# Mamba, quantized attention, LoRA experts, point-cloud local attention, masked linear and FFN

A Trainium2 kernel in Tile, and a series of changes to it. Each change is traced through the code, then its result is given.

The kernel runs a Mamba block, then a point-cloud stage, then a masked linear layer and a feed-forward block. The point-cloud stage has four phases, two layers by two batches; each phase is cut into sets of up to 48 points, and every set is an item that passes through edges, scores, softmax, weighting, `attend`, `back` and `collect` in successive iterations. Work that prepares a phase stands in `plan` as pairs of key and function: the list is sorted by key, and `todo(i)` traces every entry whose key is at most `i`. In that preparation the tensor engine multiplies the centre features in `self.ctr` by a weight, the scalar and vector engines split the product into three BF16 parts in `ct1`, and nine DMAs in `stack` regroup them into `ct` for the matmuls of `attend`. The framework derives the waits between conflicting reads and writes from the order in which they are traced.

## The inputs

The reference program's inputs, by name, type and shape:

~~~text
x: float32 [2, 64, 1024]
ctx_4096: float32 [2, 1024, 1024]
L0_xattn_x1_scale: float32 [1]
L0_xattn_x1_zp: float32 [1]
L0_xattn_x2_scale: float32 [1]
L0_xattn_x2_zp: float32 [1]
L0_attn_in_proj_w: float32 [18560, 1024]
L0_attn_conv_w: float32 [10240, 1, 4]
L0_attn_conv_b: float32 [10240]
L0_attn_dt_bias: float32 [128]
L0_attn_A_log: float32 [128]
L0_attn_D: float32 [128]
L0_attn_norm_w: float32 [8192]
L0_attn_out_proj_w: float32 [1024, 8192]
L0_ffn_base_W: float32 [1024, 1024]
L0_ffn_router_W: float32 [8, 1024]
L0_ffn_lora_A: float32 [8, 1024, 16]
L0_ffn_lora_B: float32 [8, 16, 1024]
L1_xattn_W_lin1: float32 [128, 512]
L1_xattn_b_lin1: float32 [128]
L1_xattn_W_lin2: float32 [128, 512]
L1_xattn_b_lin2: float32 [128]
L1_xattn_W_conv1: float32 [64, 128]
L1_xattn_W_conv2: float32 [128, 128]
L1_xattn_W_conv3: float32 [64, 256]
L1_attn_weight: float32 [1024, 1024]
L1_attn_mask: int32 [1024, 1024]
L1_ffn_w12: float32 [2048, 1024]
L1_ffn_b12: float32 [2048]
L1_ffn_w3: float32 [1024, 1024]
L1_ffn_b3: float32 [1024]
~~~

## The kernel

This version passes the check below. Parts that the changes do not touch are left out, as marked.

~~~python
from contextlib import ExitStack
from itertools import chain
import numpy as np
import concourse.bass as bass
import concourse.tile as tile
from concourse import mybir
from concourse._compat import with_exitstack
F32 = mybir.dt.float32
F16 = mybir.dt.float16
BF16 = mybir.dt.bfloat16
I32 = mybir.dt.int32
AF = mybir.ActivationFunctionType
ALU = mybir.AluOpType
AX = mybir.AxisListType
PSUM = bass.MemoryType.PSUM
DRAM = bass.MemoryType.DRAM
P = 128
D = 1024
KC = D // P
NB = 2
S = 64
EPS = 1e-5
ROUND = 12582912.0
DIN = 8192
G = 8
NCHUNK = 145
CPG = 8
HPG = 16
NP = 1024
K = 10
NM = 4
TP = 3
QP = 4 * TP
SG = 48
NBK = SG // TP
LPAD = 8
NPP = 1032
CP = 36
CU = 3
NCU = -(-NPP // (CP * CU))
ENGINES = {mybir.EngineType.PE, mybir.EngineType.DVE, mybir.EngineType.Activation, mybir.EngineType.Pool}
WITH_SP = ENGINES | {mybir.EngineType.SP}
PERM1 = (2, 0, 3, 1)
PERM2 = (1, 3, 0, 2)
NEG = -1.0e30
C_ID, C_U, C_C, C_B32, C_MASK, C_IDX, C_REV = 0, 128, 256, 384, 512, 544, 552
C_W = 560
# ... lines 48 to 61 left out
def spread():
    c = np.zeros((3, CP, CP // QP, P), np.float32)
    for q in range(CP // QP):
        for r in range(P):
            if r % 32 < TP * K:
                c[:, QP * q + TP * (r // 32) + (r % 32) // K, q, r] = 1.0
    return c.reshape(3 * CP, CP // QP, P)
def shifted(t, extra, dims):
    return bass.AP(t.tensor, t.offset + extra, [list(t.ap[0])] + [list(d) for d in dims])
class Kernel:
    def __init__(self, ctx, tc, a, out):
        self.ctx, self.tc, self.nc, self.a, self.out = ctx, tc, tc.nc, a, out
        self.n = 0
    def nm(self, s):
        self.n += 1
        return f"{s}_{self.n}"
    def t(self, pool, shape, dt=F32, tag=None, bufs=None):
        kw = {} if bufs is None else {"bufs": bufs}
        return pool.tile(shape, dt, tag=tag, name=self.nm(tag), **kw)
    def consts(self):
        nc = self.nc
        self.cpool = self.ctx.enter_context(self.tc.tile_pool(name="consts", bufs=1))
# ... lines 84 to 102 left out
    def stats(self, pool, src):
        nc = self.nc
        p = src.shape[0]
        n = (src.shape[1] + 511) // 512
        st = self.t(pool, [P, n, 6], tag="ln_st")
        for j in range(n):
            nc.vector.bn_stats(st[:p, j, :], src[:, 512 * j:512 * (j + 1)])
        return self.rstd(pool, st[:p], p)
    def rstd(self, pool, st, p=P):
        nc = self.nc
        mv = self.t(pool, [P, 2], tag="ln_mv")
        nc.vector.bn_aggr(mv[:p], st)
        sd = self.t(pool, [P, 1], tag="ln_sd")
        nc.scalar.activation(sd[:p], mv[:p, 1:2], AF.Sqrt, bias=self.eps[:p], scale=1.0)
        r = self.t(pool, [P, 1], tag="ln_r")
        nc.vector.reciprocal(r[:p], sd[:p])
        return mv[:, 0:1], r
# ... lines 120 to 123 left out
        def guess():
            nc.vector.bn_aggr(mv, st)
            ts(t, mv[:, 1:2], EPS, None, ALU.add)
            nc.vector.tensor_scalar(ti, t.bitcast(I32), 1, None, ALU.logical_shift_right)
            ts(yi, ti, -1.0, float(0x5F3759DF), ALU.mult, ALU.add)
            nc.vector.tensor_copy(y, yi.bitcast(F32))
        def newton():
            u = self.t(pool, [P, 1], tag="nw_u")[:p]
            for _ in range(3):
                nc.vector.scalar_tensor_tensor(u, y, t, y, ALU.mult, ALU.mult)
                ts(u, u, -0.5, 1.5, ALU.mult, ALU.add)
                nc.vector.tensor_tensor(y, y, u, ALU.mult)
# ... lines 136 to 150 left out
    def filled(self, pt, n):
        for _ in range(n):
            self.nc.tensor.matmul(pt[:, 0:256], self.ident, self.cst[:, 0:256], start=True, stop=True)
# ... lines 154 to 165 left out
    def quant_attention(self, sb, wp, op, gp, rp, ps, pout, ppy):
# ... lines 167 to 170 left out
        def fetch(j):
            c = self.t(op, [P, 4, D], tag="ow") if j < 2 else self.t(wp, [P, 4, D], tag="w")
            for k in range(2):
                r = 512 * (j % 2) + 256 * k
                nc.sync.dma_start(c[:, 2 * k:2 * k + 2, :], a["ctx_4096"][j // 2, r:r + 256, :].rearrange("(k p) n -> p k n", p=P))
            halves.append(c)
        for j in range(4):
            fetch(j)
# ... lines 179 to 190 left out
        def scaled(v, which):
            nc.scalar.activation(v, v, AF.Identity, bias=sc[:, 2 * which + 1:2 * which + 2], scale=inv[:, 2 * which:2 * which + 1])
        def rounded(dst, v):
            nc.vector.tensor_scalar(v, v, ROUND, ROUND, ALU.add, ALU.max)
            nc.vector.tensor_scalar(dst, v, ROUND + 255.0, ROUND + 128.0, ALU.min, ALU.subtract)
# ... lines 196 to 201 left out
        def product(dst, b, kp, cq):
            r = slice(S * b, S * (b + 1))
            for k2 in range(2):
                kc = 2 * kp + k2
                for n in range(2):
                    nc.tensor.matmul(dst[r, n, :], ones16 if dst is pc else hT[:, kc, r], cq[:, k2, 512 * n:512 * (n + 1)],
                                     start=(kc == 0), stop=(kc == KC - 1))
# ... lines 209 to 211 left out
        for i in range(2 * 4):
# ... lines 213 to 224 left out
            product(pc, b, kp, cq)
            waiting.append((po, b, kp, cq))
            if i >= 1:
                while waiting:
# ... lines 229 to 243 left out
        def update(q, c):
            nc.vector.scalar_tensor_tensor(self.x[:, c], po[:, q, :], s12, self.x[:, c], ALU.mult, ALU.add)
# ... lines 246 to 261 left out
    def mamba(self):
        nc, tc, a = self.nc, self.tc, self.a
        with ExitStack() as es:
            pool = lambda n, b, **k: es.enter_context(tc.tile_pool(name=n, bufs=b, **k))
# ... lines 266 to 286 left out
            def side(n):
                for _ in range(n):
                    next(pieces, None)
            def settle():
                while late:
                    late.pop(0)()
            def project(first, n):
                w = self.t(wp, [P, 4, KC, P], tag="w")
                nc.sync.dma_start(w[:, :n], a["in_proj_w"][:, first:first + n])
                pt = self.t(pin, [P, 4, P], tag="pin")
                for c in range(n):
                    for kc in range(KC):
                        nc.tensor.matmul(pt[:, c, :], w[:, c, kc, :], hT[:, kc, :], start=(kc == 0), stop=(kc == KC - 1))
                return pt
            def conv(dst, pt, cc):
# ... lines 302 to 307 left out
                for c in range(4):
                    rv = raw[:, c, :].rearrange("p (b s) -> p b s", b=NB)
                    pv = pre[:, c, :].rearrange("p (b s) -> p b s", b=NB)
                    for s in range(1, 4):
                        nc.vector.scalar_tensor_tensor(pv[:, :, s:], rv[:, :, :S - s], convw[:, cc + c, 3 - s:4 - s], pv[:, :, s:], ALU.mult, ALU.add)
                late.append(lambda: nc.scalar.activation(dst, pre, AF.Silu))
            dtp = self.dtp
            pt = project(0, 1)
# ... lines 316 to 377 left out
            def mixed(g, st):
                py = st["py"] = self.t(ppy, [P, NB, CPG, S], tag="py")
                for c in range(CPG):
                    for b in range(NB):
                        r = slice(S * b, S * b + S)
                        for o in range(2):
                            nc.tensor.matmul(py[64 * o:64 * o + 64, b, c, :], st["xs"][r, c, 64 * o:64 * o + 64], st["mt"][r, 2 * c + o, :],
                                             start=True, stop=True, skip_group_check=True)
# ... lines 386 to 401 left out
            def rms(g, st):
                pv = self.t(ps, [P, 1], tag="misc")
                nc.tensor.matmul(pv, st["s2"], self.ones[:, 0:1], start=True, stop=True)
                sd = self.t(gp, [P, 1], tag="sd")
                nc.scalar.activation(sd, pv, AF.Sqrt, bias=self.eps, scale=1.0 / (CPG * P))
                st["rs"] = self.t(gp, [P, 1], tag="rs")
                nc.vector.reciprocal(st["rs"], sd)
# ... lines 409 to 420 left out
            def accumulate(g, st):
                pf = st["po"].rearrange("p a b -> p (a b)")
                if g == 0:
                    nc.vector.tensor_scalar(acc, pf, st["rs"], None, ALU.mult)
                else:
                    nc.vector.scalar_tensor_tensor(acc, pf, st["rs"], acc, ALU.mult, ALU.add)
            prev = None
            for g in range(G):
                cs, h0 = grp(g)
                st = dict(xc=self.t(gp, [P, CPG, P], tag="xc"), sg=self.t(gp, [P, CPG, P], tag="sg"), rl=[])
                for q in range(2):
                    rl = self.t(hp, [P, 8, S], tag="rl")
                    nc.gpsimd.tensor_tensor(rl, cm.unsqueeze(1).to_broadcast([P, 8, S]),
                                            dtT[:, 1, h0 + 8 * q:h0 + 8 * q + 8].unsqueeze(2).to_broadcast([P, 8, S]), ALU.mult)
                    st["rl"].append(rl)
                for q in range(2):
                    pt = project(17 + 16 * g + 4 * q, 4)
# ... lines 438 to 478 left out
            def update(q, c):
                nc.vector.scalar_tensor_tensor(self.x[:, c], prev["pq"][q], prev["rs"], self.x[:, c], ALU.mult, ALU.add)
# ... lines 481 to 490 left out
        def base(n, kcs):
            for kc in kcs:
                nc.tensor.matmul(po[n], hT[:, kc, :], self.w_base[n][:, kc, :], start=(kc == 0), stop=False)
        def lora(n):
            nc.tensor.matmul(po[n], midT, self.w_lb[:, 512 * n:512 * n + 512], start=False, stop=True)
# ... lines 496 to 504 left out
        def first_max(v, tag):
            m, oh, k = small(1, tag + "m"), small(8, tag + "o"), small(1, tag + "k")
            nc.vector.tensor_reduce(m, v, AX.X, ALU.max)
            nc.vector.scalar_tensor_tensor(oh, v, m, rev, ALU.is_equal, ALU.mult)
            nc.vector.tensor_reduce(k, oh, AX.X, ALU.max)
            nc.vector.tensor_scalar(oh, oh, k, None, ALU.is_equal)
            return m, oh
# ... lines 512 to 542 left out
    def point_ranks(self, sb, rp, ps, other):
        nc, a = self.nc, self.a
        self.place = self.t(self.cpool, [P, NB, NM, KC], I32, tag="place")
        V = nc.vector
# ... lines 547 to 556 left out
        def split(v, tag):
            h, l = col(tag + "h"), col(tag + "l")
            V.tensor_scalar(h, v, 4097.0, None, ALU.mult)
            V.tensor_tensor(l, h, v, ALU.subtract)
            V.tensor_tensor(h, h, l, ALU.subtract)
            V.tensor_tensor(l, v, h, ALU.subtract)
            return h, l
# ... lines 564 to 585 left out
        X = self.t(sb, [P, 3, 2, 2, NB, KC], I32, tag="X")
# ... lines 587 to 590 left out
        X = X.rearrange("p j k v b c -> p j k (v b c)")
        W = 2 * NB * KC
        ts = lambda o, i, s1, op, s2=None, op2=None: V.tensor_scalar(o, i, s1, s2, op, op2) if op2 else V.tensor_scalar(o, i, s1, None, op)
        tt = V.tensor_tensor
        AND, OR, XOR, SHL, SHR, SAR = (ALU.bitwise_and, ALU.bitwise_or, ALU.bitwise_xor, ALU.logical_shift_left,
                                       ALU.logical_shift_right, ALU.arith_shift_right)
        V.tensor_copy(X[:, :, 1, :], X[:, :, 0, :])
        H = [X[:, j, 1, :] for j in range(3)]
        iw = lambda tag: self.t(sb, [P, W], I32, tag=tag)
        m, d, u, w = iw("hm"), iw("hd"), iw("hu"), iw("hw")
        for k in range(9, 0, -1):
            low = (1 << k) - 1
            yield
            for i in range(3):
                ts(m, H[i], 31 - k, SHL, 31, SAR)
                if i == 0:
                    ts(u, m, low, AND)
                    tt(H[0], H[0], u, XOR)
                else:
                    tt(d, H[0], H[i], XOR)
                    tt(u, d, m, OR)
                    tt(w, u, m, XOR)
                    ts(u, u, low, AND)
                    ts(w, w, low, AND)
                    tt(H[0], H[0], u, XOR)
                    tt(H[i], H[i], w, XOR)
        yield
        tt(H[1], H[1], H[0], XOR)
        tt(H[2], H[2], H[1], XOR)
        ts(d, H[2], 1, SHR)
        for s in (1, 2, 4, 8):
            ts(u, d, s, SHR)
            tt(d, d, u, XOR)
        for i in range(3):
            tt(H[i], H[i], d, XOR)
        yield
        Y = self.t(sb, [P, 3, 2 * W], I32, tag="Y")
        XX = X.rearrange("p j k w -> p j (k w)")
        for s, mask in ((16, 0x030000FF), (8, 0x0300F00F), (4, 0x030C30C3), (2, 0x09249249)):
            ts(Y, XX, s, SHL)
            tt(Y, Y, XX, OR)
            ts(XX, Y, mask, AND)
        key = self.t(sb, [P, 2 * W], I32, tag="key")
        ts(key, XX[:, 0, :], 2, SHL)
        ts(Y[:, 0, :], XX[:, 1, :], 1, SHL)
        tt(key, key, Y[:, 0, :], OR)
        tt(key, key, XX[:, 2, :], OR)
        yield
        hl_i = self.t(sb, [P, 2, 2 * W], I32, tag="hl_i")
        ts(hl_i[:, 0, :], key, 10, SHR)
        ts(hl_i[:, 1, :], key, 1023, AND, 10, SHL)
        idx = self.t(sb, [P, KC], I32, tag="idx")
        V.tensor_copy(idx, self.cst[:, C_IDX:C_IDX + KC])
        lo3 = hl_i[:, 1, :].rearrange("p (w c) -> p w c", c=KC)
        tt(lo3, lo3, idx.unsqueeze(1).to_broadcast([P, 2 * W // KC, KC]), OR)
        hl = self.t(sb, [P, 2, 2 * W], tag="hl")
        V.tensor_copy(hl, hl_i)
        V.tensor_scalar(hl[:, 0, :], hl[:, 0, :], 1048576.0, None, ALU.mult)
        yield
        yield
        pk = self.t(ps, [P, P], tag="misc")
        nc.tensor.transpose(pk, hl.rearrange("p a w -> p (a w)"), self.ident)
        hlT = self.t(sb, [P, P], tag="hlT")
        V.tensor_copy(hlT, pk)
        rows = self.t(self.dram, [2, NM, NB, NP], tag="rows")
        yield
        nc.scalar.dma_start(rows.rearrange("a m b (c p) -> (a m b c) p", p=P), hlT)
        neg = self.t(sb, [P, 2 * W], tag="neg")
        V.tensor_scalar(neg, hl[:, 1, :], -1.0, None, ALU.mult)
        tables, loaded = [], []
        def fetch(mm, b):
            hi_r, lo_r = self.t(rp, [P, NP], tag="hi_r"), self.t(rp, [P, NP], tag="lo_r")
            nc.scalar.dma_start(hi_r, rows[0, mm, b, :].partition_broadcast(P))
            nc.scalar.dma_start(lo_r, rows[1, mm, b, :].partition_broadcast(P))
            loaded.append((hi_r, lo_r))
        def scatter(k, c):
            g, rank, place = tables[k]
            nc.gpsimd.indirect_dma_start(out=place[:, :], out_offset=bass.IndirectOffsetOnAxis(ap=rank[:, c:c + 1], axis=0),
                                         in_=self.cst[:, C_IDX + c:C_IDX + c + 1], in_offset=None)
        order = [(mm, b) for mm in range(NM) for b in range(NB)]
        yield
        fetch(*order[0])
        yield
        for j, (mm, b) in enumerate(order):
            hi_r, lo_r = loaded.pop(0)
            sums = self.t(sb, [P, KC], tag="sums", bufs=2)
            for c in range(KC):
                yield
                if c == 2 and j + 1 < len(order):
                    fetch(*order[j + 1])
                cc = (mm * NB + b) * KC + c
                df = self.t(rp, [P, NP], tag="df")
                V.scalar_tensor_tensor(df, hi_r, hl[:, 0, cc:cc + 1], lo_r, ALU.subtract, ALU.add)
                nc.scalar.activation(df, df, AF.Sign, bias=neg[:, cc:cc + 1], scale=1.0, accum_out=sums[:, c:c + 1])
                if j >= 4:
                    scatter(c % 4, 2 * (j - 4) + c // 4)
            rank = self.t(sb, [P, KC], I32, tag="rank", bufs=8)
            V.tensor_scalar(rank, sums, -0.5, 0.5 * (NP - 1), ALU.mult, ALU.add)
            tables.append((b * NM + mm, rank, self.t(self.dram, [NP, 1], tag=f"place{b}{mm}")))
        for k in range(4 * KC):
            if k % 3 == 0:
                yield
                next(other, None)
            scatter(4 + k % 4, k // 4)
        yield
        for _ in other:
            yield
        pl = self.t(sb, [NB * NM * KC, P], tag="hlT")
        def fetch_places(pl=pl, tables=tables):
            for g, rank, place in tables:
                nc.sync.dma_start(pl[KC * g:KC * g + KC, :], place.rearrange("(g p) a -> g (p a)", p=P))
        def turn_places(ps, pl=pl):
            pt = self.t(ps, [P, NB * NM * KC], tag="misc")
            nc.tensor.transpose(pt, pl, self.ident[0:64, 0:64])
            V.tensor_copy(self.place.rearrange("p b m c -> p (b m c)"), pt)
        self.fetch_places, self.turn_places = fetch_places, turn_places
    def fused_weights(self, layer, rp, gp, pin):
        nc, a = self.nc, self.a
        o = 64 * layer
        buf = self.t(rp, [P, NP], tag="lo_r")
        wl, wc, wv = buf[:, 0:2 * P].rearrange("p (h n) -> p h n", h=2), buf[:, 2 * P:2 * P + 260].rearrange("p (m c) -> p m c", m=NM), buf[:, 520:520 + o]
        nc.vector.memset(wc[:, :, 64:65], 0.0)
        nc.sync.dma_start(wl, a[f"W_lin{layer}_n"])
        nc.sync.dma_start(wc[:, :, 0:64], a[f"W_lin{layer}_c"])
        nc.sync.dma_start(wc[:, 0, 64:65], a[f"b_lin{layer}"].unsqueeze(1))
        nc.sync.dma_start(wv, a[f"W_conv{layer}"])
        return self.fused_pieces(layer, wl, wc, wv, gp, pin)
    def fused_pieces(self, layer, wl, wc, wv, gp, pin):
        nc, o = self.nc, 64 * layer
        wz, wctr = self.gw[layer]
        pt = self.t(pin, [P, 512], tag="pin")
        pz = pt[:, 0:2 * o].rearrange("p (h n) -> p h n", h=2)
        for hp in range(2):
            nc.tensor.matmul(pz[:, hp, :], wl[:, hp, :], wv, start=True, stop=True)
        for m in range(NM):
            nc.tensor.matmul(pt[:65, 2 * o:3 * o], wc[:, m, :], wv, start=(m == 0), stop=(m == NM - 1))
        yield
        rest = self.t(gp, [P, 2, o], tag="cpre")
        nc.vector.tensor_copy(rest, pz)
        for j in range(3):
            nc.vector.tensor_copy(wz[j], rest)
            if j < 2:
                nc.vector.tensor_tensor(rest, rest, wz[j], ALU.subtract)
        nc.vector.tensor_copy(wctr, pt[:65, 2 * o:3 * o])
        yield
    def neighbours(self, ph, perm, start):
        nc, ps, layer, b = self.nc, self.g_ps, ph["layer"], ph["b"]
        o = 64 * layer
        plan = []
        def begin():
            f = ph["f"] = ph["f"] if layer == 1 else ph["first"]["out"]
            if start:
                fT = self.t(self.g_feat, [P, KC, 64], tag="fT", bufs=1)
                pt = self.t(ps, [P, KC, 64], tag="misc")
                for c in range(KC):
                    nc.tensor.transpose(pt[:, c, :], f[:, c * P:(c + 1) * P], self.ident[0:64, 0:64])
                ph["fT"] = fT, pt
        def begin1():
            f = ph["f"]
            if start:
                fT, pt = ph.pop("fT")
                nc.vector.tensor_copy(fT, pt)
                ph["src"] = self.t(self.g_dram, [NP, 64], tag=f"src{layer}{b}")
                nc.sync.dma_start(ph["src"].rearrange("(c p) f -> p c f", p=P), fT)
                ph["rows"] = self.t(self.g_dram, [64, NP], tag=f"rows{layer}{b}")
                nc.sync.dma_start(ph["rows"], f)
            ph["cen"], ph["win"] = self.cen[ph["k"] % 2], self.win[ph["k"] % 2]
            if not start:
                for q in range(2):
                    for hp in range(2):
                        pt = self.t(ps, [P, 512], tag="misc")
                        nc.tensor.matmul(pt, self.own[:, P * hp:P * hp + P], ph["f"][:, 512 * q:512 * q + 512], start=True, stop=True)
                        (nc.vector.tensor_copy if hp else nc.scalar.copy)(ph["cen"][:, hp, 512 * q:512 * q + 512], pt)
                return
            rows = ph["rows"]
            rv = rows.rearrange("(hp h c) n -> h c hp n", hp=2, h=2)
            for r in range(8):
                nc.sync.dma_start(ph["cen"][16 * r:16 * r + 16, :, :NP], rv[r // 4])
        def begin2():
            half = ph["half"] = self.t(self.g_feat, [64, NP], F16, tag="half", bufs=1)
            nc.scalar.copy(half, ph["f"])
            ph["ct1"] = self.t(self.g_feat, [CP * CU, NCU, 3, o], BF16, tag="ct1", bufs=1)
        def begin3():
            nc.scalar.copy(self.ctr[0:64, :NP], ph["half"])
        plan += [(start - 15, begin), (start - 14.5, begin1), (start - 14, begin2), (start - 13, begin3)]
        def centre(c0, n):
            w = CP * CU
            def work():
                pt = self.t(ps, [P, 8 // layer, o], tag="misc")
                for c in range(n):
                    nc.tensor.matmul(pt[:w, c, :], self.ctr[:, (c0 + c) * w:(c0 + c) * w + w], self.gw[layer][1], start=True, stop=True)
                ph["pt"] = pt
            def first():
                nc.scalar.copy(ph["ct1"][:, c0:c0 + n, 0, :], ph["pt"][:w, :n])
            def rest():
                pt, ct = ph["pt"], ph["ct1"]
                rest = ph["rest"] = self.t(self.g_feat, [w, 8 // layer, o], tag="crest", bufs=1)
                nc.vector.tensor_tensor(rest[:, :n], pt[:w, :n], ct[:, c0:c0 + n, 0, :], ALU.subtract)
            def second():
                nc.scalar.copy(ph["ct1"][:, c0:c0 + n, 1, :], ph["rest"][:, :n])
            def third():
                ct, rest = ph["ct1"], ph["rest"]
                nc.vector.tensor_tensor(ct[:, c0:c0 + n, 2, :], rest[:, :n], ct[:, c0:c0 + n, 1, :], ALU.subtract)
            return [work, first, rest, second, third]
        for j, c0 in enumerate(range(0, NCU, 8 // layer)):
            for k, w in enumerate(centre(c0, min(8 // layer, NCU - c0))):
                plan.append((start - 12 + 2 * j + k / 2 if start else -3.9 + 0.2 * j + 0.04 * k, w))
        def stack():
            ct = ph["ct"] = self.t(self.g_feat, [3 * CP, NCU, CU, o], BF16, tag="ct", bufs=2)
            for j in range(3):
                for u in range(CU):
                    nc.sync.dma_start(ct[CP * j:CP * j + CP, :, u, :], ph["ct1"][CP * u:CP * u + CP, :, j, :])
        plan.append((start - 5.5 if start else -1, stack))
        def gather(c, m):
            def work():
                if m == 0:
                    ph[c] = self.t(self.g_feat, [P, NM, 64], tag="sl", bufs=3)
                k = self.place[:, b, perm[m], c:c + 1]
                nc.gpsimd.indirect_dma_start(out=ph[c][:, m, :], out_offset=None, in_=ph["src"][:, :],
                                             in_offset=bass.IndirectOffsetOnAxis(ap=k, axis=0))
            return work
        def place(c):
            def rows():
                pm = ph["pm"] = self.t(self.g_feat, [P, 4, NM, 16], tag="pm", bufs=2)
                nc.scalar.copy(pm, ph[c].rearrange("p m (h f) -> p h m f", h=4))
            def turn():
                pm, pt = ph["pm"], self.t(ps, [P, 2, P], tag="misc")
                for hp in range(2):
                    nc.tensor.transpose(pt[:, hp, :], pm[:, 2 * hp:2 * hp + 2].rearrange("p h m f -> p (h m f)"), self.ident)
                ph["placed"] = pt
            def put():
                win = ph["win"].rearrange("p n a -> p a n")
                nc.scalar.copy(win[:, :, LPAD + P * c:LPAD + P * c + P], ph["placed"])
                if c == 0:
                    head = ph["head"] = self.t(self.g_feat, [P, 2, 2 * TP, K], tag="head", bufs=1)
                    nc.scalar.copy(head, win[:, :, LPAD:LPAD + K].unsqueeze(2).to_broadcast([P, 2, 2 * TP, K]))
                    for i in range(4):
                        nc.scalar.copy(head[:, :, i, i + 6:], win[:, :, LPAD + i + 5:LPAD + i + 6].to_broadcast([P, 2, K - 6 - i]))
                if c == KC - 1:
                    e = LPAD + NP
                    nc.scalar.copy(win[:, :, e:e + 4], win[:, :, e - 1:e].to_broadcast([P, 2, 4]))
            return rows, turn, put
        lead = 8 if start else 7
        for c in range(KC):
            for m in range(NM):
                g = NM * c + m
                t = start - lead + g * 2 // 3
                plan.append((t - (0.25 if g % 3 == 1 else 0.5) * (t >= 0), gather(c, m)))
            later = 0.5 * (g % 3 == 1)
            for k, w in zip((0.5 + later, 1 + later, 1.5 + later) if start or c > 1 else (1, 1, 1) if c == 0 else (2, 2, 2.5), place(c)):
                plan.append((t + k, w))
        return sorted(plan, key=lambda x: x[0])
    def edges(self, it):
        nc, x, win, cen, i0, nb = self.nc, it["x"], it["ph"]["win"], it["ph"]["cen"], it["i0"], it["nb"]
        xv = x[:, :, 0:nb, 0:TP * K].rearrange("p a r (n k) -> p a r n k", k=K)
        r0 = 0 if i0 else 2
        i1 = i0 + TP * r0
        over = shifted(win, 2 * (LPAD + i1 - 5), [[1, 2], [2 * TP, nb - r0], [2, TP], [2, K]])
        mid = shifted(cen, i1, [[NPP, 2], [TP, nb - r0], [1, TP], [0, K]])
        nc.gpsimd.tensor_tensor(xv[:, :, r0:nb], over, mid, ALU.subtract)
        if r0:
            over = it["ph"]["head"].rearrange("p a (r n) k -> p a r n k", n=TP)
            mid = shifted(cen, 0, [[NPP, 2], [TP, r0], [1, TP], [0, K]])
            nc.gpsimd.tensor_tensor(xv[:, :, 0:r0], over, mid, ALU.subtract)
    def apart(self, it, h2):
        nc, nb = self.nc, it["nb"]
        r = slice(64 * h2, 64 * h2 + 64)
        dst, src = it["xz"][r, :, 0:nb, h2, :], it["x"][r, :, 0:nb, :]
        if h2 and (it["layer"] == 2 or it["first"] and it["b"] == 0):
            nc.vector.tensor_copy(dst, src)
        else:
            nc.scalar.copy(dst, src)
    def scores(self, it):
        nc, x, xz, nb = self.nc, it["x"], it["xz"], it["nb"]
        sc = it["sc"] = self.t(self.g_pa, [P, NBK, 32], tag="sc")[:, 0:nb]
        nc.tensor.matmul(sc, self.ident16, self.mask16.unsqueeze(1).to_broadcast([P, nb, 32]), start=True, stop=False, skip_group_check=True)
        for k in range(nb):
            for hp in range(2):
                nc.tensor.matmul(sc[64 * hp:64 * hp + 64, k, :], xz[:, hp, k].rearrange("p a j -> p (a j)"), x[:, hp, k, :], start=False, stop=(it["layer"] == 2), skip_group_check=True)
    def maxima(self, it):
        nc, nb, sc = self.nc, it["nb"], it["sc"]
        mx = it["mx"] = self.t(self.g_a, [P, NBK], BF16, tag="mx")[:, 0:nb]
        nc.vector.tensor_reduce(mx, sc, AX.X, ALU.max)
        e = it["e"] = self.t(self.g_a, [P, NBK, 32], tag="e")[:, 0:nb]
        if it["layer"] == 2:
            nc.vector.tensor_tensor(e, sc, mx.unsqueeze(2).to_broadcast([P, nb, 32]), ALU.subtract)
    def exponentials(self, it):
        nc, nb, e = self.nc, it["nb"], it["e"]
        if it["layer"] == 1:
            nc.tensor.matmul(it["sc"], self.nident16, it["mx"].unsqueeze(2).to_broadcast([P, nb, 32]), start=False, stop=True, skip_group_check=True)
        nc.scalar.activation(e, it["sc"] if it["layer"] == 1 else e, AF.Exp, scale=0.125)
    def normalize(self, it):
        nc, nb, e = self.nc, it["nb"], it["e"]
        z = self.t(self.g_a, [P, NBK], tag="z")[:, 0:nb]
        nc.vector.tensor_reduce(z, e, AX.X, ALU.add)
        nc.vector.reciprocal(z, z)
        nc.gpsimd.tensor_tensor(e, e, z.unsqueeze(2).to_broadcast([P, nb, 32]), ALU.mult)
    def turn(self, it):
        at = it["at"] = self.t(self.g_a, [P, NBK, 32], tag="at")[:, 0:it["nb"]]
        self.nc.vector.transpose(at.rearrange("p b j -> p (b j)"), it["e"].rearrange("p b j -> p (b j)"))
    def weighted(self, it):
        nc, xz, nb, layer = self.nc, it["xz"], it["nb"], it["layer"]
        wz, _ = self.gw[layer]
        if layer == 1:
            u = self.t(self.g_a, [P, 2, NBK, 32], tag="u", bufs=2)
            it["u"] = u.rearrange("p a b o -> p b a o")
            for ob in range(2):
                pu = self.t(self.g_ps, [P, NBK, 32], tag="misc")[:, 0:nb]
                for j in range(3):
                    for h in range(4):
                        nc.tensor.matmul(pu[32 * h:32 * h + 32], wz[:, j, h // 2, h % 2, 32 * ob:32 * ob + 32], it["x"][:, h // 2, 0:nb, :],
                                         start=(j == 0), stop=(j == 2), skip_group_check=True)
                it["pu"].append((u[:, ob, 0:nb], pu))
            return
        u = it["u"] = self.t(self.g_a, [P, NBK, 64 * layer], tag="u", bufs=2)
        kb = 8 // layer
        for k0 in range(0, nb, kb):
            pu = self.t(self.g_ps, [P, kb, 64 * layer], tag="misc")
            for k in range(kb):
                for j in range(3):
                    for hp in range(2):
                        nc.tensor.matmul(pu[64 * hp:64 * hp + 64, k, :], xz[:, hp, k0 + k].rearrange("p a j -> p (a j)"), wz[j][:, hp, :],
                                         start=(j == 0), stop=(j == 2), skip_group_check=True)
            nc.scalar.copy(u[:, k0:k0 + kb], pu)
    def turn_u(self, it):
        for u, pu in it["pu"]:
            self.nc.vector.transpose(u.rearrange("p b j -> p (b j)"), pu.rearrange("p b j -> p (b j)"))
    def attend(self, it):
        nc, o, i0 = self.nc, 64 * it["layer"], it["i0"]
        nq = it["nb"] // 4
        op = self.t(self.g_po, [P, 4, o], tag="op")
        ct = it["ph"]["ct"].rearrange("p a b o -> p (a b) o")
        for q in range(nq):
            c, e = divmod(i0 // QP + q, CP // QP)
            nc.tensor.matmul(op[:, q, :], self.spread[:, e, :], ct[:, c, :], start=(q == 0), stop=False, skip_group_check=True)
        for q in range(nq):
            for r in range(4):
                nc.tensor.matmul(op[32 * r:32 * r + 32, q, :], it["at"][:, 4 * q + r, :], it["u"][:, 4 * q + r, :], start=False, stop=True, skip_group_check=True)
        oT = it["oT"] = self.t(self.g_a, [P, 4, o], tag="oT")
        nc.scalar.copy(oT[:, :nq], op[:, :nq])
    def back(self, it):
        nc, o, nq = self.nc, 64 * it["layer"], it["nb"] // 4
        w = P // o
        pt = it["pt"] = self.t(self.g_pt, [P, 4, 4, 32], tag="pt")
        for q in range(nq // w):
            nc.tensor.transpose(pt[:, q].rearrange("p b i -> p (b i)"), it["oT"][:, w * q:w * q + w, :].rearrange("p a o -> p (a o)"), self.ident)
    def collect(self, it):
        nc, o, pt, n = self.nc, 64 * it["layer"], it["pt"], it["n"]
        nq = it["nb"] // 4
        w = P // o
        st, hm, s = it["st"], it["hm"], it["s"]
        if n == SG:
            v = pt[:, :nq // w].rearrange("p q b i -> p (q b) i")[:, :, 0:TP * K]
            nc.vector.bn_stats(st[:, s, :], v)
            g0 = it["i0"] // QP // w
            nc.vector.tensor_reduce(hm[:, g0:g0 + nq // w, :].rearrange("p g (b t) -> p (g b) t", t=TP), v.rearrange("p b (t k) -> p b t k", k=K), AX.X, ALU.max)
        else:
            for a in range(w):
                r, g0 = slice(o * a, o * a + o), it["i0"] // QP // w
                left = n if w == 1 else min(QP, n - QP * a)
                pts = [(q, k, min(TP, left - QP * q - TP * k)) for q in range(nq // w) for k in range(4) if left - QP * q - TP * k > 0]
                full = [p for p in pts if p[2] == TP]
                v = pt[r].rearrange("p q b i -> p (q b) i")
                nf = len(full)
                nc.vector.bn_stats(st[r, s, :], v[:, 0:nf, 0:TP * K])
                hv = hm[r, g0:g0 + nq // w, :].rearrange("p g n -> p (g n)")
                nc.vector.tensor_reduce(hv[:, 0:TP * nf].rearrange("p (b t) -> p b t", t=TP), v[:, 0:nf, 0:TP * K].rearrange("p b (t k) -> p b t k", k=K), AX.X, ALU.max)
                if nf < len(pts):
                    m = pts[nf][2]
                    nc.vector.bn_stats(st[r, s + 1, :], v[:, nf, 0:m * K])
                    nc.vector.tensor_reduce(hv[:, TP * nf:TP * nf + m], v[:, nf, 0:m * K].rearrange("p (t k) -> p t k", k=K), AX.X, ALU.max)
        it.clear()
    def norm_lrelu(self, dst, src, mean, r):
        nc = self.nc
        nc.vector.tensor_scalar(dst, src, mean, r, ALU.subtract, ALU.mult)
        nc.vector.scalar_tensor_tensor(dst, dst, 0.2, dst, ALU.mult, ALU.max)
    def finish(self, ph):
        nc = self.nc
        hm, st, ns = ph["hm"], ph["st"], len(ph["sets"])
        if ph["layer"] == 2:
            f = hm.rearrange("p g n -> p (g n)")[:, :NP]
            if ph["b"] == NB - 1:
                mean, r = self.rstd(self.g_hm, st)
                nc.vector.tensor_scalar(f, f, mean, r, ALU.subtract, ALU.mult)
                return self.lrelu(f, ph)
            mean, r, guess, newton = self.rstd_v(self.g_hm, st, P)
            return [guess, newton, lambda: nc.vector.tensor_scalar(f, f, mean, r, ALU.subtract, ALU.mult), lambda: self.lrelu(f, ph)]
        lo, hi = slice(0, 64), slice(64, P)
# ... lines 979 to 985 left out
        def measure():
            nc.vector.tensor_copy(sa[:, 0:ns, :], st[lo, 0:ns, :])
            nc.vector.tensor_copy(sa[:, ns:, :], st[hi, :, :])
            guess()
        def steps():
            newton()
            nc.vector.tensor_scalar(off, mean, r, -1.0, ALU.mult, ALU.mult)
        def even():
            for v, n in ((fv[:, 0:ng, 0, :], ng), (fv[:, ng, 0, :], None)):
                nc.scalar.activation(v, hm[lo, 0:n, :] if n else hm[lo, ng, :], AF.Identity, bias=off, scale=r)
        def odd():
            nc.scalar.activation(fv[:, 0:ng, 1, :], hm[hi, 0:ng, :], AF.Identity, bias=off, scale=r)
            nc.scalar.activation(fv[:, ng, 1, 0:left - QP], hm[hi, ng, 0:left - QP], AF.Identity, bias=off, scale=r)
        def both():
            even()
            odd()
        return [measure, steps, both, lambda: self.lrelu(f[:, 0:NP], ph)]
    def lrelu(self, f, ph):
        self.nc.vector.scalar_tensor_tensor(f, f, 0.2, f, ALU.mult, ALU.max)
        ph["out"] = f
    def point_cloud(self):
        nc, tc, a = self.nc, self.tc, self.a
        with ExitStack() as es:
            pool = lambda n, b, **k: (self.ctx if k.get("space") is PSUM else es).enter_context(tc.tile_pool(name=n, bufs=b, **k))
# ... lines 1010 to 1055 left out
            for layer in (1, 2):
                for b in range(NB):
                    ph = dict(layer=layer, b=b, sets=sets, k=len(phases))
                    ph["st"] = self.t(self.g_hm, [P, len(sets) + 1, 6], tag="st", bufs=2)
                    ph["hm"] = self.t(self.g_hm, [P, 43, QP] if layer == 1 else [P, 86, QP], tag=f"hm{layer}", bufs=2)
                    phases.append(ph)
                    for s, (i0, n) in enumerate(sets):
                        items.append(dict(ph=ph, layer=layer, b=b, s=s, i0=i0, n=n, nb=-(-n // (2 * QP)) * 8, st=ph["st"], hm=ph["hm"], first=(s == 0), last=(s == len(sets) - 1)))
            ns, last = len(sets), len(items)
            for b in range(NB):
                phases[b]["f"] = f0[b]
                phases[2 + b]["first"] = phases[b]
            phases[0].update(src=src)
            plan = [e for p, ph in enumerate(phases) for e in self.neighbours(ph, PERM1 if p < 2 else PERM2, ns * p)]
            plan.append((2, lambda: nc.scalar.copy(f0[1], feats[64:P])))
            plan += [(3 * ns + 2 - KC + j + 9 * (j >= KC), w) for j, w in enumerate(self.masked_weight())]
            plan = sorted(plan, key=lambda e: e[0])
            at = lambda i: items[i] if 0 <= i < last else None
            def todo(i):
                while plan and plan[0][0] <= i:
                    plan.pop(0)[1]()
            todo(-3)
            self.filled(self.t(self.g_pt, [P, 512], tag="pt"), 6)
# ... lines 1079 to 1091 left out
            def edge(i):
                it = at(i)
                if it:
                    it["pu"] = []
                    it["x"], it["xz"] = x16[i % len(x16)], xz[i % len(xz)]
                    self.edges(it)
            def iteration(i):
# ... lines 1099 to 1105 left out
                if at(i - 4):
# ... lines 1107 to 1109 left out
                    if end:
                        work = self.finish(ph)
                        if work:
                            plan.extend((i + k, w) for k, w in enumerate(work))
                            plan.sort(key=lambda e: e[0])
                if at(i - 1):
                    self.exponentials(at(i - 1))
# ... lines 1117 to 1135 left out
            def part(q, r, w, v, start=False, stop=False):
                nc.tensor.matmul(po[q][r, :], w, v[:, 512 * q:512 * q + 512], start=start, stop=stop, skip_group_check=True)
# ... lines 1138 to 1170 left out
    def mask_blocks(self, rp, ps):
# ... lines 1172 to 1175 left out
        def fetch(kc):
            mk = self.t(rp, [P, D], I32, tag="df")
            nc.scalar.dma_start(mk, a["L1_attn_mask"][:, kc, :])
            masks.append(mk)
        fetch(0)
        yield
# ... lines 1182 to 1192 left out
        def mask(kc):
            def work():
                w = self.w_attn[:, kc, :].rearrange("p (n j) -> p n j", j=32)
                nc.gpsimd.tensor_tensor(w, w, self.on[:, 32 * kc:32 * kc + 32].unsqueeze(2).to_broadcast([P, 32, 32]), ALU.mult)
            return work
        def load(kc):
            return lambda: nc.sync.dma_start(self.w_attn[:, kc, :], a["L1_attn_weight"][:, kc, :])
        return [load(kc) for kc in range(KC)] + [mask(kc) for kc in range(KC)]
    def biased(self, j):
        self.nc.tensor.matmul(self.p12[j], self.ident[0:4, j:j + 1].to_broadcast([4, P]), self.bias, start=True, stop=False)
    def masked_linear_and_ffn(self):
        nc, tc, a = self.nc, self.tc, self.a
        with ExitStack() as es:
            sb = es.enter_context(tc.tile_pool(name="l_sb", bufs=1))
# ... lines 1207 to 1213 left out
            def product(po, hT, w, n, kcs, biased):
                for kc in kcs:
                    nc.tensor.matmul(po, hT[kc // 4][:, kc % 4, :], half(w[:, kc, :], n), start=(kc == 0 and not biased), stop=(kc == KC - 1))
# ... lines 1217 to 1226 left out
            def normed(st):
                mean, r = self.rstd(sb, st)
                h = self.t(sb, [P, D], tag="h")
                hT = []
                for n in range(2):
                    nc.vector.tensor_scalar(half(h, n), half(self.x, n), mean, r, ALU.subtract, ALU.mult)
                for n in range(2):
                    hT.append(turn(h, n))
                return hT
            p12, po = self.p12, self.lo
# ... lines 1237 to 1257 left out
            for n in range(2):
                product(po[n], aT, w_3, n, range(4), False)
            aT.append(turn(act, 1))
            for n in range(2):
                product(po[n], aT, w_3, n, range(4, KC), False)
# ... lines 1263 to 1265 left out
    def run(self):
        self.consts()
        self.dram = self.ctx.enter_context(self.tc.tile_pool(name="k_dram", bufs=1, space=DRAM))
        self.mamba()
        with self.tc.tile_pool(name="g_win", bufs=2) as self.g_win:
            self.point_cloud()
            self.masked_linear_and_ffn()
@with_exitstack
def tile_kernel(ctx: ExitStack, tc: tile.TileContext, a, out):
    Kernel(ctx, tc, a, out).run()
def laid_out(inp):
# ... lines 1277 to 1286 left out
    r["norm_w"] = ch(f["L0_attn_norm_w"])
    r["dt_params"] = np.stack([f["L0_attn_dt_bias"], f["L0_attn_A_log"]], axis=1)
    r["D"] = f["L0_attn_D"]
    r["out_proj_w"] = f["L0_attn_out_proj_w"].T.reshape(64, P, D).transpose(1, 0, 2)
# ... lines 1291 to 1306 left out
def kernel(**inputs):
# ... lines 1308 to 1311 left out
    args = {k: nc.dram_tensor(f"in_{k}", v.shape, mybir.dt.from_np(v.dtype), kind="ExternalInput").ap() for k, v in arrays.items()}
    out = nc.dram_tensor("out_0", (NB, S, D), F32, kind="ExternalOutput").ap()
# ... lines 1314 to 1318 left out
~~~

## The check

Each version is built for the chip and then run in the instruction-level simulator with its race detector on. The run must end, and the outputs must be finite and agree with the reference within bounds. A version can fail by a data race (a PSUM bank conflict among them), a semaphore race, a deadlock, NaN or inf, wrong values, a read of memory that it has not written, or a refusal by the build. The simulator fills memory that was never written with NaN and refuses most reads of bytes that still belong to an earlier tile. Tile gives a tile its slot at its first write; tiles of one tag take their slots in the order in which the code first writes them, while other ready work may be reordered; a deadlock over slots is found when the kernel is built.

## Change 1, to the kernel above

~~~diff
--- before.py
+++ after.py
@@ -772,7 +772,7 @@
             ph["ct1"] = self.t(self.g_feat, [CP * CU, NCU, 3, o], BF16, tag="ct1", bufs=1)
         def begin3():
             nc.scalar.copy(self.ctr[0:64, :NP], ph["half"])
-        plan += [(start - 15, begin), (start - 14.5, begin1), (start - 14, begin2), (start - 13, begin3)]
+        plan += [(start - 15, begin), (start - 14.5, begin1), (start - 14 if start else -2, begin2), (start - 13 if start else -1.5, begin3)]
         def centre(c0, n):
             w = CP * CU
             def work():
@@ -794,13 +794,13 @@
             return [work, first, rest, second, third]
         for j, c0 in enumerate(range(0, NCU, 8 // layer)):
             for k, w in enumerate(centre(c0, min(8 // layer, NCU - c0))):
-                plan.append((start - 12 + 2 * j + k / 2 if start else -3.9 + 0.2 * j + 0.04 * k, w))
+                plan.append((start - 12 + 2 * j + k / 2 if start else ((-1, -0.5, -0.5, 0, 0), (0, 0.5, 0.5, 1, 1))[j][k], w))
         def stack():
             ct = ph["ct"] = self.t(self.g_feat, [3 * CP, NCU, CU, o], BF16, tag="ct", bufs=2)
             for j in range(3):
                 for u in range(CU):
                     nc.sync.dma_start(ct[CP * j:CP * j + CP, :, u, :], ph["ct1"][CP * u:CP * u + CP, :, j, :])
-        plan.append((start - 5.5 if start else -1, stack))
+        plan.append((start - 5.5 if start else 1, stack))
         def gather(c, m):
             def work():
                 if m == 0:
~~~

For the phase with `start` 0, this change gives `begin2`, `begin3`, the five `centre` steps of both blocks, and `stack` later keys in `plan`, ending with `stack` at 1. Two things are to be checked: whether `stack` is traced after every write to `ct1`, including the last `third` at its own key, and whether `ph["ct"]` is filled before the first item's `attend` reads it.

`NCU` is `-(-1032 // 108)`, which is 10, and layer 1 takes 8 columns a block, so there are two blocks. `begin2` at -2 makes `ct1` and `begin3` at -1.5 fills `self.ctr`. Block 0 then has keys -1, -0.5, -0.5, 0, 0 and block 1 has 0, 0.5, 0.5, 1, 1.

Python's sort is stable, and `neighbours` appends block 0, block 1, then `stack`. At key 0 block 0's `second` and `third` precede block 1's `work`, which replaces `ph["pt"]`. At key 1 the order is `second`, `third`, `stack`. Columns 0:8 and 8:10 of all three parts are written before the nine DMAs read them.

Keys count iterations, as `plan.extend((i + k, w)` shows, so `stack` is due at step 1. `self.exponentials(at(i - 1))` takes item 0 in `iteration(1)`. `attend` reads `it["at"]`, which `turn` makes after `normalize` has scaled the `e` written there. With `turn` and `attend` still ahead of item 0, `ct` is filled first.

Verdict: it passes the check.

Result: the version passed the check.

## Change 2, on top of change 1

~~~diff
--- before.py
+++ after.py
@@ -772,7 +772,7 @@
             ph["ct1"] = self.t(self.g_feat, [CP * CU, NCU, 3, o], BF16, tag="ct1", bufs=1)
         def begin3():
             nc.scalar.copy(self.ctr[0:64, :NP], ph["half"])
-        plan += [(start - 15, begin), (start - 14.5, begin1), (start - 14 if start else -2, begin2), (start - 13 if start else -1.5, begin3)]
+        plan += [(start - 15, begin), (start - 14.5, begin1), (start - 14, begin2), (start - 13, begin3)]
         def centre(c0, n):
             w = CP * CU
             def work():
~~~

This change restores the keys `start - 14` and `start - 13` for `begin2` and `begin3` in every phase, while the first phase's `centre` steps and `stack` keep their keys around 0. Two things are to be checked: whether `self.ctr` holds the first phase's `half` until both `work` calls read it, and whether `ct1` is allocated before `first` and complete before `stack`.

`begin3` of the first phase now runs at -13 and copies `half`, written at -14, into `self.ctr[0:64, :NP]`. The two `work` calls read `self.ctr` at keys -1 and 0. The next writer is `begin3` of the second phase, at `ns - 13`. `nb` is bounded by `NBK`, 16, so a set has at most 48 points, and 1024 points need at least 22 sets. That key is 9 or more, so both `work` calls read the first phase's features.

`begin2` calls `self.t` for `ct1` at -14. The slot is given at the first write, `first` of block 0 at -0.5. Block 0 ends with `second` and `third` at 0, ahead of block 1's `work` in the stable sort, and block 1 ends with `second` and `third` at 1.

`stack`, also at 1, is appended after both blocks, so it stays behind `third`. All 10 columns of the three parts are then written. The second phase's first write to its `ct1` is at `ns - 11.5`, at least 10.5, long after `stack`.

Verdict: it passes the check.

Result: the version passed the check.

## Change 3, on top of change 1

~~~diff
--- before.py
+++ after.py
@@ -800,7 +800,7 @@
             for j in range(3):
                 for u in range(CU):
                     nc.sync.dma_start(ct[CP * j:CP * j + CP, :, u, :], ph["ct1"][CP * u:CP * u + CP, :, j, :])
-        plan.append((start - 5.5 if start else 1, stack))
+        plan.append((start - 5.5 if start else -1, stack))
         def gather(c, m):
             def work():
                 if m == 0:
~~~

This change moves the first phase's `stack` from key 1 to key -1, leaving the `centre` steps at their keys from -1 to 1. Two things are to be checked: whether `ph["ct"]` is filled before the first `attend` reads it, and whether every part of `ct1` that the DMAs in `stack` read has been written by `first`, `second` and `third` when `stack` is traced.

`stack` assigns `ph["ct"]` at key -1. `attend` of item 0 needs `it["at"]`, which `turn` makes from `e`, and `e` is written by `self.exponentials(at(i - 1))` in `iteration(1)`. Key -1 is earlier than that step, so `ph["ct"]` exists and its DMAs are traced before the first `attend`.

For `ct1` the sorted order of the first phase is: `begin2` at -2, which calls `self.t` for `ct1` and writes nothing into it; `begin3` at -1.5; block 0's `work` at -1; `stack` at -1; then `first` and `rest` at -0.5. The sort is stable and `stack` is appended after `work`, so they keep that order at the shared key. `work` writes only the PSUM tile in `ph["pt"]`.

The writers of `ct1` are `first`, `second` and `third`, with keys from -0.5 to 1. When the nine DMAs of `stack` are traced, none of the six writes has been. No read-after-write edge can exist, so the DMAs read `ct1` while its bytes are unwritten and still belong to an earlier tile.

Verdict: it reads memory that it has not written, or goes out of bounds.

Result: the version read memory that it had not written, or went out of bounds.

~~~text
RuntimeError: Attempt to read data for sbuf tensor ct1_590_4072 (id: 455) accessed memory that's potentially conflicting with
  - w_502_3698 (line 80, id: 388)
~~~

## Change 4, to the kernel above

~~~diff
--- before.py
+++ after.py
@@ -800,7 +800,7 @@
             for j in range(3):
                 for u in range(CU):
                     nc.sync.dma_start(ct[CP * j:CP * j + CP, :, u, :], ph["ct1"][CP * u:CP * u + CP, :, j, :])
-        plan.append((start - 5.5 if start else -1, stack))
+        plan.append((start - 5.5 if start else 0.9, stack))
         def gather(c, m):
             def work():
                 if m == 0:
~~~

This change moves the first phase's `stack` from key -1 to key 0.9 and leaves the `centre` steps at their keys below -3. Two things are to be checked: whether `ph["ct"]` is set and loaded before `attend` of the first item reads it, and whether `ct1`, with `bufs=1`, still holds the first phase's three parts when the DMAs in `stack` read them.

Keys count iterations: `finish`'s work is added with `plan.extend((i + k, w)`, and `todo(i)` pops every key up to `i`. Key 0.9 is therefore due by step 1. In `iteration(0)` `at(i - 1)` is `None`; `self.exponentials(at(i - 1))` first takes item 0 in `iteration(1)`. `attend` reads `it["at"]` and `it["u"]`, and `at` needs `normalize` and `turn` after that call. `turn` and `attend` are still ahead of item 0 when `stack` is traced, so `ph["ct"]` is set and its nine DMAs are traced before the matmuls that read it.

The two `centre` blocks run at -3.9 to -3.74 and at -3.7 to -3.54. `first`, `second` and `third` of both write columns 0:8 and 8:10 of all three parts, so `ct1` is complete long before 0.9.

The next tile of tag `ct1` belongs to the second phase, whose `first` has key `ns - 11.5`. With at most 48 points in a set, `ns` is at least 22, so that write is at 10.5 or later. The single slot still holds the first phase's parts at 0.9.

Verdict: it passes the check.

Result: the version passed the check.

## Change 5, to the kernel above

~~~diff
--- before.py
+++ after.py
@@ -794,7 +794,7 @@
             return [work, first, rest, second, third]
         for j, c0 in enumerate(range(0, NCU, 8 // layer)):
             for k, w in enumerate(centre(c0, min(8 // layer, NCU - c0))):
-                plan.append((start - 12 + 2 * j + k / 2 if start else -3.9 + 0.2 * j + 0.04 * k, w))
+                plan.append((start - 12 + 2 * j + k / 2 if start else ((-1, -0.5, -0.5, 0, 0), (0, 0.5, 0.5, 1, 1))[j][k], w))
         def stack():
             ct = ph["ct"] = self.t(self.g_feat, [3 * CP, NCU, CU, o], BF16, tag="ct", bufs=2)
             for j in range(3):
~~~

This change moves the first phase's `centre` steps from keys below -3 to keys from -1 to 1, with `begin2`, `begin3` and `stack` left where they are. Two things are to be checked: whether all of `ct1` is written before the DMAs in `stack` read it, and whether each block's steps use their own `ph["pt"]` and `ph["rest"]` before the other block replaces them.

`begin2` at -14 calls `self.t` for `ct1` and writes nothing into it. The only writers are `first`, `second` and `third`. Block 0 now has `work` at -1, `first` and `rest` at -0.5, `second` and `third` at 0; block 1 has its steps at 0, 0.5, 0.5, 1 and 1. `stack` keeps `start - 5.5 if start else -1`, which is -1 here.

In the stable sort block 0's `work` comes just before `stack` at -1, since it is appended earlier, and every write to `ct1` comes after it. `work` fills only `ph["pt"]`. The nine DMAs of `stack` are thus traced with zero of the six writes before them, so no wait can order them behind a producer.

The blocks themselves stay apart: block 0's `third` at 0 precedes block 1's `work` at 0 by append order, and block 1 replaces `ph["rest"]` at 0.5. That does not help the DMAs, which read `ct1` while its bytes are unwritten and still belong to an earlier tile.

Verdict: it reads memory that it has not written, or goes out of bounds.

Result: the version read memory that it had not written, or went out of bounds.

~~~text
RuntimeError: Attempt to read data for sbuf tensor ct1_579_4009 (id: 446) accessed memory that's potentially conflicting with
  - w_502_3698 (line 80, id: 388)
~~~

## Change 6, on top of change 2

~~~diff
--- before.py
+++ after.py
@@ -794,7 +794,7 @@
             return [work, first, rest, second, third]
         for j, c0 in enumerate(range(0, NCU, 8 // layer)):
             for k, w in enumerate(centre(c0, min(8 // layer, NCU - c0))):
-                plan.append((start - 12 + 2 * j + k / 2 if start else ((-1, -0.5, -0.5, 0, 0), (0, 0.5, 0.5, 1, 1))[j][k], w))
+                plan.append((start - 12 + 2 * j + k / 2 if start else -3.9 + 0.2 * j + 0.04 * k, w))
         def stack():
             ct = ph["ct"] = self.t(self.g_feat, [3 * CP, NCU, CU, o], BF16, tag="ct", bufs=2)
             for j in range(3):
~~~

This change returns the first phase's `centre` steps to keys from -3.9 upwards, with `begin2` and `begin3` still ahead of them and `stack` still at key 1. Two things are to be checked: whether `self.ctr` is written before the first `work` reads it, and whether `stack` at key 1 fills `ph["ct"]` before the first item's `attend` reads it.

`begin2` at -14 writes `half`, and `begin3` at -13 copies it into `self.ctr[0:64, :NP]`. The first `work` has key -3.9 and the second -3.7, both behind -13. The next `begin3` is the second phase's, at `ns - 13`; sets of at most 48 points make `ns` at least 22, so it comes at 9 or later. Both `work` calls read the first phase's features.

The block steps end at -3.74 and -3.54, so all three parts of `ct1` are written before `stack` at 1. The second phase's first write under tag `ct1` is at `ns - 11.5`, 10.5 or more, so the single slot is undisturbed when the nine DMAs read it.

Keys count iterations, as `plan.extend((i + k, w)` shows, so `stack` is due at step 1. That is the step in which `self.exponentials(at(i - 1))` first takes item 0. `attend` needs the `it["at"]` that `turn` makes after `normalize` has scaled that `e`; with `turn` and `attend` still to come, `ph["ct"]` is filled before it is read.

Verdict: it passes the check.

Result: the version passed the check.
